# A change to a kernel

A Trainium2 kernel in raw Bass. Each change is traced through the code before it is run; then its result is given, and at the end why.

## The inputs

The reference program's inputs, by name, type and shape:

~~~text
x: float32 [256, 1024]
src: int32 [8192]
dst: int32 [8192]
L0_gnn_W_hh: float32 [2048, 1024]
L0_gnn_b_hh: float32 [1024]
L0_gnn_W_oo: float32 [2048, 1024]
L0_gnn_b_oo: float32 [1024]
L0_gnn_W_ho: float32 [2048, 1024]
L0_gnn_b_ho: float32 [1024]
L0_gnn_W_a: float32 [1024, 1]
L0_gnn_b_a: float32 [1]
L0_gnn_W_hn: float32 [2048, 1024]
L0_gnn_b_hn: float32 [1024]
L0_gnn_W_on: float32 [2048, 1024]
L0_gnn_b_on: float32 [1024]
L1_gnn_W: float32 [1024, 1024]
L1_gnn_a: float32 [1, 2048]
~~~

## The kernel

This version passes the check below. Parts that the changes do not touch are left out, as marked.

~~~python
from contextlib import ExitStack
import concourse.bass as bass
from concourse import mybir
P = 128
N = 256
D = 1024
E = 8192
NH = 64
E_HH, E_OO = 128, 640
E_ST = E_HH + E_OO
E_HO = E - E_ST
JH = E_HO // P
JS = JH // 2
JO = E_OO // P
Q = 64
NC = (N // Q) ** 2
U = 4
NT = -(-(JH + NC - 1) // 2) * 2
LAG = 4
NG = 3
NR = 4
KC = D // P
NS = 4
NB = 4
SLOPE, EPS_L1, EPS_LN = 0.1, 1e-5, 1e-5
BIG = 3.0e38
# ... lines 27 to 31 left out
ALU = mybir.AluOpType
ACT = mybir.ActivationFunctionType
AX = mybir.AxisListType.X
def gnn_two_layers(nc, x, src, dst, W_hh, b_hh, W_oo, b_oo, W_ho, b_ho, W_a, b_a, W_hn, b_hn, W_on, b_on,
                   L1_W, L1_a, out):
    ctx = ExitStack()
    with ctx:
        def sb(name, shape, dt=F32, stack=ctx):
            return stack.enter_context(nc.sbuf_tensor(name, shape, dt))
        def sem(name):
            return ctx.enter_context(nc.semaphore(name))
        x_nat = sb("x_nat", [P, 2, D])
        xT_hi = sb("xT_hi", [P, KC, N], F32R)
# ... lines 45 to 97 left out
        hh_x = sb("hh_x", [P, 2, KC, P], F32, before_halves)
# ... lines 99 to 129 left out
        last = ExitStack()
        PT = sb("PT", [P, 2, N], F32, last)
# ... lines 132 to 134 left out
        x1 = sb("x1", [P, 2, D], F32, last)
        h1 = sb("h1", [P, 2, D], F32, last)
        y1 = sb("y1", [P, 2, D], F32, last)
        y2 = sb("y2", [P, 2, D], F32, last)
        bn_bc = sb("bn_bc", [P, 2, D], F32, last)
        last.close()
        soft = junk[:].bitcast(F32)
        tab_dram = [nc.dram_tensor(f"table{k}_scratch", [N, D], F32, kind="Internal").ap() for k in range(2)]
        key_dram = nc.dram_tensor("key_rows_scratch", [2, NT, P], U8, kind="Internal").ap()
        ps = ctx.enter_context(nc.psum_tensor("ps", [P, 4096], F32))
        G0, G1 = ps[:, 0:2048], ps[:, 2048:4096]
        def flat(T, a=0, b=KC):
            return T[:, a:b, :].rearrange("p c n -> p (c n)")
        def row_of(t):
            return rows[:, t - 1, :] if t <= NR else last_rows[:]
        def bank(b):
            return ps[:, b * 512:(b + 1) * 512]
# ... lines 152 to 163 left out
        biases_in = sem("biases_in")
        w_in = [sem(f"w_in{i}") for i in range(NS)]
        hi_made = sem("hi_made")
        lo_made = sem("lo_made")
        lo_pool = sem("lo_pool")
        chunk_used = sem("chunk_used")
# ... lines 170 to 172 left out
        pe_step = sem("pe_step")
        act_step = sem("act_step")
        dve_step = sem("dve_step")
# ... lines 176 to 182 left out
        gathered = sem("gathered")
# ... lines 184 to 186 left out
        quarter_hi = sem("quarter_hi")
        scattered = sem("scattered")
        both_made = sem("both_made")
        x1_less_one = sem("x1_less_one")
        out_in = sem("out_in")
        stream = [("oo", W_oo, k) for k in range(0, 2 * KC, 2)]
        stream += [("ho", W_ho, k) for k in range(0, KC, 2)]
        stream += [("hh", W_hh, k) for k in range(0, 2 * KC, 2)]
        stream += [("ho", W_ho, k) for k in range(KC, 2 * KC, 2)]
        for k in range(0, 2 * KC, 2):
            stream += [("hn", W_hn, k), ("on", W_on, k)]
        stream += [("l1", L1_W, k) for k in range(0, KC, 2)]
        chunks = [(name, k + i) for name, _, k in stream for i in range(2)]
        END = {"ooA": 8, "ooB": 16, "hoA": 24, "hh": 40, "hoB": 48, "updx": 64, "upd": 80, "h1": 88}
        UX = END["hoB"] + 2 * NB
        def by_pool(n):
            if n < END["hoB"]:
                return False
            if n < UX:
                return True
            return n % 4 == 3
        def split(n):
            return not END["hoA"] <= n < END["hh"]
        def hi_count(n):
            return sum(split(m) for m in range(n + 1))
        def lo_count(n, pool):
            return sum(split(m) and by_pool(m) == pool for m in range(n + 1))
        PE_STAGES = ["xT0", "xT1", "totals", "x_rowsT", "perm0", "perm1", "keysT", "hoB_0", "PT", "zT0", "zT1", "q1",
                     "x1T0", "x1T1", "h_0", "albc", "hp0", "hp1"]
        ACT_STAGES = ["xT0", "xT1", "hh_x", "ooB_out", "D_oo", "D_hh", "counts", "soft0", "soft1", "zT0", "both0", "zT1",
                      "both1", "q0_low", "q1_low", "sd0", "x1_0", "sd1", "x1T0", "x1T1", "h1_0", "h1_1", "lrelu",
                      "exp0", "relu0", "exp1", "relu1", "sd2", "out0", "sd3"]
        DVE_STAGES = ["xT0", "xT1", "tot", "totals", "columns", "ooA_out", "placed0", "placed1", "keys", "hoA_b", "key_u8",
                      "hoA_lo", "hoB_lo", "maxima", "P", "PT", "zT0",
                      "zT1", "var0", "scale0", "var1", "x1_1", "x1T0", "x1T1", "dots0", "al", "dots1", "lr", "ET", "row_sums",
                      "var2", "scale2", "var3", "out1"]
        def pe_at(s):
            return PE_STAGES.index(s) + 1
        def act_at(s):
            return ACT_STAGES.index(s) + 1
        def dve_at(s):
            return DVE_STAGES.index(s) + 1
        block = ctx.enter_context(nc.Block())
        @block.sync
        def _(sp):
            def x_half(k):
                own = slice(k * D // 2, (k + 1) * D // 2)
                sp.dma_start(x_nat[:, :, own], x[:, own].rearrange("(h p) d -> p h d", p=P)).then_inc(x_in[k], 16)
            x_half(0)
            for n, (name, W, k) in enumerate(stream):
                if n >= NS:
                    last_of = 2 * (n - NS) + 1
                    if not split(last_of):
                        sp.wait_ge(chunk_used, last_of + 1)
                    else:
                        sp.wait_ge(lo_made, lo_count(last_of, False))
                    if lo_count(last_of, True):
                        sp.wait_ge(lo_pool, lo_count(last_of, True))
                sp.dma_start(W_raw[:, n % NS, :, :], W[k * P:(k + 2) * P, :].rearrange("(i p) d -> p i d", p=P)) \
                  .then_inc(w_in[n % NS], 16)
                if n == 0:
                    x_half(1)
                if n == NS - 1:
                    sp.dma_start(bias_bc[:, 1, :], b_oo.partition_broadcast(P)).then_inc(biases_in, 16)
                    sp.dma_start(wa_bc[:], W_a.rearrange("d o -> (d o)").partition_broadcast(P)).then_inc(consts_in, 16)
                    sp.dma_start(ba_bc[:], b_a.partition_broadcast(P)).then_inc(consts_in, 16)
                    for k, b in ((0, b_hh), (2, b_ho)):
                        sp.dma_start(bias_bc[:, k, :], b.partition_broadcast(P)).then_inc(biases_in, 16)
            sp.wait_ge(act_step, act_at("out0"))
            sp.dma_start(out[0:P, :], y2[:, 0, :]).then_inc(out_in, 16)
            sp.wait_ge(dve_step, dve_at("out1"))
            sp.dma_start(out[P:N, :], y2[:, 1, :]).then_inc(out_in, 16)
            sp.wait_ge(out_in, 32)
        @block.gpsimd
        def _(pool):
            mine = [0]
            def link(ins):
                mine[0] += 1
                ins.then_inc(pool_done, 1)
                pool.wait_ge(pool_done, mine[0])
# ... lines 267 to 291 left out
            def lows(a, b):
                for n in range(a, b):
                    if by_pool(n):
                        pool.wait_ge(hi_made, hi_count(n))
                        ga.tensor_tensor(W_lo[:, n % NB, :], W_raw[:, n // 2 % NS, n % 2, :],
                                         W_hi[:, n % NB, :].bitcast(F32), ALU.subtract).then_inc(lo_pool, 1)
            def fetch_sources(t):
                pool.indirect_dma_start(row_of(t), None, tab_dram[0], bass.IndirectOffsetOnAxis(st_col[:, 0, t:t + 1], 0)) \
                    .then_inc(sources_in[t - 1], 16)
            def add_targets(t):
                pool.wait_ge(sources_in[t - 1], 16)
                pool.indirect_dma_start(row_of(t), None, tab_dram[1], bass.IndirectOffsetOnAxis(st_col[:, 1, t:t + 1], 0),
                                        compute_op=ALU.add).then_inc(rows_in[t - 1], 16)
# ... lines 305 to 310 left out
            def ends(t):
                if t >= U:
                    pool.wait_ge(scattered, 1 + JO + t - U + 1)
                ga.tensor_scalar(sc_r[:, t % U, :], irow[:, 1:Q + 1], keys[:, t, 0:1], None, ALU.is_equal)
                ga.tensor_scalar(sc_l[:, t % U, 1, :], irow[:, 1:Q + 1], keys[:, t, 1:2], None, ALU.is_equal) \
                  .then_inc(ends_made, 1)
            pool.wait_ge(dve_step, dve_at("key_u8"))
            pool.dma_start(key_dram.rearrange("k t m -> t k m"), key_u8[:]).then_inc(keys_out, 16)
            pool.wait_ge(keys_out, 16)
            for a, b in ((0, 2), (2, NT)):
                pool.dma_start(key_rows[:, :, a * P:b * P],
                               key_dram[:, a:b, :].rearrange("k t m -> k (t m)").partition_broadcast(P)) \
                                   .then_inc(keys_back if a else first_keys_back, 16)
            pool.wait_ge(chunk_used, END["hh"])
            for q in range(2):
                for i, part in enumerate((xT_hi, xT_lo) if q == 0 else (xT_lo, xT_hi)):
                    ga.tensor_copy(x_both[:, :, q, i, :], part[:, :, q * Q:(q + 1) * Q]).then_inc(both_made, 1)
            for t in range(NT):
                ends(t)
                if t % 12 == 8 and t // 12 < NB:
                    lows(END["hoB"] + t // 12, END["hoB"] + t // 12 + 1)
            lows(END["hoB"] + NB, len(chunks))
            pool.wait_ge(pe_step, pe_at("x1T1"))
            ga.tensor_scalar(x1[:], x1[:], -1.0, None, ALU.add).then_inc(x1_less_one, 1)
        @block.scalar
        def _(act):
# ... lines 337 to 344 left out
            def high(n):
                act.wait_ge(w_in[n // 2 % NS], 16 * (n // 2 // NS + 1))
                if END["hh"] <= n < END["hh"] + NB:
                    act.wait_ge(chunk_used, n - END["hh"] + END["hoA"] - NB + 1)
                elif n >= NB:
                    act.wait_ge(chunk_used, n - NB + 1)
                sa.copy(W_hi[:, n % NB, :], W_raw[:, n // 2 % NS, n % 2, :]).then_inc(hi_made, 1)
            def highs(a, b):
                for n in range(a + NB, min(b + NB, len(chunks))):
                    high(n)
            def x_high(k):
                act.wait_ge(pe_step, pe_at(f"xT{k}"))
                sa.copy(flat(xT_hi, 4 * k, 4 * k + 4), G0[:, k * D:(k + 1) * D]).then_inc(act_step, 1)
            def places(k):
                own = slice(k * Q, (k + 1) * Q)
                sa.copy(place_no[:, own, :], irow[:, own].unsqueeze(2).broadcast_to([P, Q, JS])).then_inc(places_made, 1)
            def static_distances(a, b):
                for t in range(a, b):
                    for k in range(2):
                        sa.activation(st_oh[:, k, t, :], irow[:, 0:N], ACT.Abs, bias=st_colf[:, k, t:t + 1], scale=-1.0) \
                          .then_inc(st_dist_made, 1)
            def static_onehots(k):
                act.wait_ge(st_dist_made, 2 * (1 + JO))
                sa.activation(st_oh[:, k, :, :], st_oh[:, k, :, :], ACT.Relu, bias=1.0, scale=-1.0).then_inc(st_oh_made, 1)
# ... lines 369 to 404 left out
            def take_sums(kind, logits, counts):
                for T, b in ((S_log, logits), (S_cnt, counts)):
                    ins = sa.copy(T[:, kind, :, :].rearrange("p h n -> p (h n)"), bank(b))
                ins.then_inc(act_step, 1)
            def table_high(tab, acc, a, b):
                for q in range(a, b):
                    r = (q % 2) * Q
                    sa.copy(tab[0:Q, q, :], acc[r:r + Q, (q // 2) * D:(q // 2 + 1) * D]).then_inc(quarter_hi, 1)
# ... lines 413 to 432 left out
            def distance(j):
                sa.activation(oh_dist[:, j % 2, :, :], key_rows[:, :, 2 * j * P:2 * (j + 1) * P], ACT.Abs,
                              bias=pcol[:, 1:2]).then_inc(dist_made, 1)
            def onehot(j):
                act.wait_ge(dist_made, j + 1)
                if j >= 2:
                    act.wait_ge(gathered, 2 * j - 2)
                sa.activation(oh[:, j % 2, :, :], oh_dist[:, j % 2, :, :], ACT.Relu, bias=1.0, scale=-1.0) \
                  .then_inc(oh_made, 1)
            def scale_ends(t):
                act.wait_ge(ends_made, t + 1)
                act.wait_ge(reduced, t + 1)
                sa.activation(sc_l[:, t % U, 0, :], sc_l[:, t % U, 1, :], ACT.Copy, scale=keys[:, t, 2:3]) \
                  .then_inc(scaled, 1)
# ... lines 447 to 459 left out
            for t in range(NT - 4, NT):
                scale_ends(t)
            act.wait_ge(gathered, NT)
            act.dma_start(bn_bc[0:Q, 0, :], b_hn.partition_broadcast(Q)).then_inc(biases_in, 16)
            act.dma_start(bn_bc[Q:P, 0, :], b_on.partition_broadcast(Q)).then_inc(biases_in, 16)
            act.dma_start(bn_bc[:, 1, :], b_on.partition_broadcast(P)).then_inc(biases_in, 16)
            act.wait_ge(scattered, 1 + JO + NT)
            for q in range(2):
                ins = sa.copy(S_cnt[q * Q:(q + 1) * Q, 2, :, :],
                              G0[Q:P, 0:D].rearrange("p (h q n) -> p q h n", h=2, n=N)[:, q, :, :])
            ins.then_inc(act_step, 1)
            highs(END["hoB"], END["hoB"] + NB)
            act.wait_ge(dve_step, dve_at("maxima"))
            for h in range(2):
                sa.activation(S_log[:, :, h, :], S_log[:, :, h, :], ACT.Exp, bias=small[:, h:h + 1]) \
                    .then_inc(act_step, 1)
            highs(END["hoB"] + NB, UX)
            for s in range(2):
                act.wait_ge(pe_step, pe_at(f"zT{s}"))
                sa.copy(flat(zT_hi, 4 * s, 4 * s + 4), G0[:, 0:D]).then_inc(act_step, 1)
                act.wait_ge(act_step, act_at(f"zT{s}"))
                for q in range(2):
                    ins = sa.copy(z_both[:, 4 * s:4 * s + 4, q, q, :],
                                  zT_hi[:, 4 * s:4 * s + 4, q * Q:(q + 1) * Q])
                ins.then_inc(act_step, 1)
                highs(UX + 2 * s, UX + 2 * s + 2)
            highs(UX + 4, END["upd"] - 2)
            def deviation(h):
                sa.activation(deviations[:, h:h + 1], small[:, 41 + 2 * h:42 + 2 * h], ACT.Sqrt, bias=eps_ln[:, 0:1]) \
                    .then_inc(act_step, 1)
            def warm_up(func, to):
                sa.activation(warm[:, to:to + 1], eps_ln[:, 0:1], func)
            warm_up(ACT.Sqrt, 0)
            act.wait_ge(chunk_used, END["upd"] - 2)
            sa.copy(y2[0:Q, 0, :], G0[Q:P, D:2 * D]).then_inc(act_step, 1)
            act.wait_ge(pe_step, pe_at("q1"))
            sa.copy(y2[Q:P, 0, :], G1[0:Q, 0:D]).then_inc(act_step, 1)
            highs(END["upd"] - 2, END["upd"])
            def normalise_first_half(dest):
                sa.activation(dest, y1[:, 0, :], ACT.Identity, bias=small[:, 10:11], scale=small[:, 8:9]) \
                    .then_inc(act_step, 1)
            act.wait_ge(dve_step, dve_at("var0"))
            deviation(0)
            act.wait_ge(dve_step, dve_at("scale0"))
            normalise_first_half(x1[:, 0, :])
            act.wait_ge(dve_step, dve_at("var1"))
            deviation(1)
            for h in range(2):
                act.wait_ge(pe_step, pe_at(f"x1T{h}"))
                sa.copy(xT_hi[:, :, h * P:(h + 1) * P], G0[:, h * D:(h + 1) * D].rearrange("p (c n) -> p c n", n=P)) \
                    .then_inc(act_step, 1)
            highs(END["upd"], END["h1"])
            warm_up(ACT.Exp, 1)
            for h in range(2):
                act.wait_ge(dve_step, dve_at(f"dots{h}"))
                sa.copy(h1[:, h, :], G1[:, h * D:(h + 1) * D]).then_inc(act_step, 1)
            act.wait_ge(dve_step, dve_at("lr"))
            sa.activation(PT[:], PT[:], ACT.Exp, scale=-1.0).then_inc(act_step, 1)
            act.wait_ge(dve_step, dve_at("row_sums"))
            for h in range(2):
                act.wait_ge(pe_step, pe_at(f"hp{h}"))
                for part, func in ((y2, ACT.Exp), (y1, ACT.Relu)):
                    sa.activation(part[:, h, :], G1[:, h * D:(h + 1) * D], func, scale=small[:, 6 + h:7 + h]) \
# ... lines 523 to 531 left out
        def _(dve):
            v = nc.vector
            mine = [0]
            def link(ins):
                mine[0] += 1
                ins.then_inc(dve_done, 1)
                dve.wait_ge(dve_done, mine[0])
            said = [0]
            def stage(name):
                assert DVE_STAGES[said[0]] == name, name
                said[0] += 1
                v.nop().then_inc(dve_step, 1)
            def low(n):
                if not by_pool(n):
                    dve.wait_ge(hi_made, hi_count(n))
                    v.tensor_tensor(W_lo[:, n % NB, :], W_raw[:, n // 2 % NS, n % 2, :],
                                    W_hi[:, n % NB, :].bitcast(F32), ALU.subtract).then_inc(lo_made, 1)
            def lows(a, b):
                for n in range(a, b):
                    low(n)
            def x_low(k):
                own = (4 * k, 4 * k + 4)
                dve.wait_ge(act_step, act_at(f"xT{k}"))
                link(v.tensor_tensor(flat(xT_lo, *own), G0[:, k * D:(k + 1) * D], flat(xT_hi, *own).bitcast(F32),
                                     ALU.subtract))
                stage(f"xT{k}")
            def tiles_of(s):
                cols = slice(s * JS, (s + 1) * JS)
                link(v.tensor_tensor(tile_oh[:], slot_b[:, 0, cols].unsqueeze(2).broadcast_to([P, JS, NT]),
                                     irow[:, 0:NT].unsqueeze(1).broadcast_to([P, JS, NT]), ALU.is_equal))
            def tile_values(s, k):
                cols = slice(s * JS, (s + 1) * JS)
                link(v.tensor_tensor(tile_val[:, :, k, :], tile_oh[:],
                                     val[:, k, cols].unsqueeze(2).broadcast_to([P, JS, NT]), ALU.mult))
            def positions_of(s):
                cols = slice(s * JS, (s + 1) * JS)
                link(v.tensor_tensor(pos_oh[:], slot_b[:, 1, cols].unsqueeze(1).broadcast_to([P, P, JS]),
                                     place_no[:], ALU.is_equal))
                stage(f"placed{s}")
            def table_out(h):
                link(v.tensor_tensor(tabs[:, 0, h, :], G1[:, h * D:(h + 1) * D], bias_bc[:, 1, :], ALU.add))
# ... lines 573 to 654 left out
            def oo_logit(t):
                dve.wait_ge(rows_in[t - 1], 16)
                link(v.scalar_tensor_tensor(junk[:], row_of(t), 0.0, wa_bc[:], ALU.max, ALU.mult,
                                            accum_out=st_logit[:, t:t + 1]))
            def hh_logit():
                acc = G0[:, 0:D]
                dve.wait_ge(chunk_used, END["hh"])
                link(v.tensor_tensor(acc, acc, bias_bc[:, 0, :], ALU.add))
                link(v.scalar_tensor_tensor(junk[:], acc, 0.0, wa_bc[:], ALU.max, ALU.mult,
                                            accum_out=st_logit[:, 0:1]))
            def split_logits(a, b):
                link(v.tensor_copy(part_b[:, 0, a:b], st_logit[:, a:b]))
                link(v.tensor_copy(part_f[:, 0, a:b], part_b[:, 0, a:b]))
                link(v.tensor_tensor(rest[:, a:b], st_logit[:, a:b], part_f[:, 0, a:b], ALU.subtract))
                link(v.tensor_copy(part_b[:, 1, a:b], rest[:, a:b]))
                link(v.tensor_copy(part_f[:, 1, a:b], part_b[:, 1, a:b]))
                link(v.tensor_tensor(part_f[:, 2, a:b], rest[:, a:b], part_f[:, 1, a:b], ALU.subtract))
            def static_operands(t, nth):
                if nth >= 2:
                    dve.wait_ge(scattered, nth - 1)
                for r in range(3):
                    ins = v.tensor_scalar(st_scr[:, nth % 2, r, :], st_oh[:, 0, t, :], part_f[:, r, t:t + 1], None,
                                          ALU.mult)
                link(ins)
                v.nop().then_inc(st_made, 1)
            def mean_logits(kind):
                Cf, Lf = (T[:, kind, :, :].rearrange("p h n -> p (h n)") for T in (S_cnt, S_log))
                link(v.tensor_scalar(soft, Cf, 1.0, None, ALU.max))
                link(v.reciprocal(soft, soft))
                link(v.tensor_tensor(Lf, Lf, soft, ALU.mult))
                link(v.tensor_scalar(soft, Cf, 0.0, -BIG, ALU.is_equal, ALU.mult))
                link(v.scalar_tensor_tensor(Lf, Lf, ba_bc[:, 0:1], soft, ALU.add, ALU.add))
            def add_bias(acc, k):
                for h in range(2):
                    link(v.tensor_tensor(acc[:, h * D:(h + 1) * D], acc[:, h * D:(h + 1) * D], bias_bc[:, k, :],
                                         ALU.add))
            def low_quarter(tab, acc, before, a, b):
                for q in range(a, b):
                    r = (q % 2) * Q
                    dve.wait_ge(quarter_hi, before + q + 1)
                    link(v.tensor_tensor(tab[Q:P, q, :], acc[r:r + Q, (q // 2) * D:(q // 2 + 1) * D],
                                         tab[0:Q, q, :].bitcast(F32), ALU.subtract))
# ... lines 697 to 727 left out
            def reduce_tile(t):
                acc = ps[:, (1 + t % NG) * D:(2 + t % NG) * D]
                dve.wait_ge(gathered, t + 1)
                v.scalar_tensor_tensor(acc, acc, 0.0, wa_bc[:], ALU.max, ALU.mult,
                                       accum_out=keys[:, t, 2:3]).then_inc(reduced, 1)
# ... lines 733 to 744 left out
            for h in range(2):
                dve.wait_ge(act_step, act_at(f"soft{h}"))
                link(v.tensor_tensor(S_log[:, :, h, :], S_log[:, :, h, :], S_cnt[:, :, h, :], ALU.mult))
                link(v.tensor_tensor(S_log[:, 0, h, :], S_log[:, 0, h, :], S_log[:, 1, h, :], ALU.add))
# ... lines 749 to 755 left out
            stage("P")
            dve.wait_ge(pe_step, pe_at("PT"))
            link(v.tensor_copy(PT[:].rearrange("p h n -> p (h n)"), bank(0)))
            stage("PT")
            lows(UX, UX + NB)
            for s in range(2):
                dve.wait_ge(act_step, act_at(f"zT{s}"))
                own = (4 * s, 4 * s + 4)
                link(v.tensor_tensor(flat(zT_lo, *own), G0[:, 0:D], flat(zT_hi, *own).bitcast(F32), ALU.subtract))
                for q in range(2):
                    of = (slice(None), slice(*own), slice(q * Q, (q + 1) * Q))
                    link(v.tensor_copy(z_both[:, slice(*own), q, 1 - q, :], zT_lo[of]))
                dve.wait_ge(act_step, act_at(f"both{s}"))
                stage(f"zT{s}")
                lows(UX + NB + 2 * s, UX + NB + 2 * s + 2)
            link(v.tensor_tensor(S_cnt[:, 0, :, :], S_cnt[:, 0, :, :], S_cnt[:, 1, :, :], ALU.add))
            link(v.tensor_tensor(S_cnt[:, 0, :, :], S_cnt[:, 0, :, :], S_cnt[:, 2, :, :], ALU.add))
            lows(UX + NB + 4, END["upd"] + NB - 2)
            def statistics(h):
                for g in range(2):
                    link(v.bn_stats(small[:, 16 + 12 * h + 6 * g:22 + 12 * h + 6 * g], y1[:, h, g * 512:(g + 1) * 512]))
                link(v.bn_aggr(small[:, 40 + 2 * h:42 + 2 * h], small[:, 16 + 12 * h:28 + 12 * h]))
            def first_half_scale(deviation):
                dve.wait_ge(act_step, act_at(deviation))
                link(v.reciprocal(small[:, 8:9], deviations[:, 0:1]))
                link(v.tensor_scalar(small[:, 10:11], small[:, 40:41], small[:, 8:9], -1.0, ALU.mult, ALU.mult))
            def normalise_second_half(dest, deviation):
                dve.wait_ge(act_step, act_at(deviation))
                link(v.reciprocal(small[:, 9:10], deviations[:, 1:2]))
                link(v.tensor_scalar(dest, y1[:, 1, :], small[:, 42:43], small[:, 9:10], ALU.subtract, ALU.mult))
            dve.wait_ge(biases_in, 128)
            for q, acc in ((0, G0[:, D:2 * D]), (1, G1[:, 0:D])):
                own = slice(q * Q, (q + 1) * Q)
                dve.wait_ge(act_step, act_at(f"q{q}_low"))
                link(v.tensor_tensor(y2[own, 0, :], y2[own, 0, :], bn_bc[own, 0, :], ALU.add))
                link(v.tensor_tensor(y1[own, 0, :], y2[own, 0, :], acc[own, :], ALU.add))
            link(v.scalar_tensor_tensor(y1[:, 0, :], y1[:, 0, :], 0.0, x_nat[:, 0, :], ALU.max, ALU.add))
            statistics(0)
            stage("var0")
            dve.wait_ge(chunk_used, END["upd"])
            link(v.tensor_tensor(y1[:, 1, :], G1[:, D:2 * D], bn_bc[:, 1, :], ALU.add))
            first_half_scale("sd0")
            stage("scale0")
            link(v.scalar_tensor_tensor(y1[:, 1, :], y1[:, 1, :], 0.0, x_nat[:, 1, :], ALU.max, ALU.add))
            statistics(1)
            stage("var1")
            normalise_second_half(x1[:, 1, :], "sd1")
            stage("x1_1")
            lows(END["upd"] + NB - 2, END["upd"] + NB)
            for h in range(2):
                dve.wait_ge(act_step, act_at(f"x1T{h}"))
                own = slice(h * P, (h + 1) * P)
                link(v.tensor_tensor(xT_lo[:, :, own], G0[:, h * D:(h + 1) * D].rearrange("p (c n) -> p c n", n=P),
                                     xT_hi[:, :, own].bitcast(F32), ALU.subtract))
                stage(f"x1T{h}")
            lows(END["upd"] + NB, END["h1"])
            dve.wait_ge(biases_in, 80)
            for h, k in ((0, 0), (0, 1), (1, 0), (1, 1)):
                if h == 0:
                    dve.wait_ge(pe_step, pe_at("h_0"))
                else:
                    dve.wait_ge(chunk_used, END["h1"])
                link(v.scalar_tensor_tensor(y1[:, h, :], G1[:, h * D:(h + 1) * D], 1.0, bias_bc[:, k, :],
                                            ALU.mult, ALU.mult, accum_out=small[:, 12 + 2 * k + h:13 + 2 * k + h]))
                if k == 0:
                    link(v.tensor_scalar(y2[:, 0, h * P:(h + 1) * P], ident[:], small[:, 12 + h:13 + h], None,
                                         ALU.mult))
                if (h, k) == (1, 0):
                    stage("al")
                if k == 1:
                    stage(f"dots{h}")
            dve.wait_ge(pe_step, pe_at("albc"))
            for h in range(2):
                link(v.tensor_scalar(PT[:, h, :], G0[:, 0:N], small[:, 14 + h:15 + h], None, ALU.add))
            link(v.scalar_tensor_tensor(PT[:], PT[:], SLOPE, PT[:], ALU.mult, ALU.max))
            stage("lr")
            dve.wait_ge(act_step, act_at("lrelu"))
            link(v.tensor_tensor(PT[:], PT[:], S_cnt[:, 0, :, :], ALU.mult))
            stage("ET")
            dve.wait_ge(pe_step, pe_at("hp0"))
            link(v.tensor_scalar(small[:, 4:6], G0[:, 512:1024].rearrange("p (h n) -> p h n", h=2)[:, :, 0],
                                 EPS_L1, None, ALU.add))
# ... lines 838 to 840 left out
            for h in range(2):
                dve.wait_ge(act_step, act_at(f"exp{h}"))
                link(v.scalar_tensor_tensor(y2[:, h, :], y2[:, h, :], 1.0, x1[:, h, :], ALU.min, ALU.add))
                dve.wait_ge(act_step, act_at(f"relu{h}"))
# ... lines 845 to 853 left out
        def _(pe):
            mm = nc.tensor.matmul
            said = [0]
            def stage(ins, name):
                assert PE_STAGES[said[0]] == name, name
                said[0] += 1
                ins.then_inc(pe_step, 1)
            def split_chunk(n):
                pe.wait_ge(lo_pool if by_pool(n) else lo_made, lo_count(n, by_pool(n)))
                return W_hi[:, n % NB, :], W_lo[:, n % NB, :]
            def dense(a, b, acc, hi, lo, blocks, first, end):
                for n in range(a, b):
                    W1, W0 = split_chunk(n)
                    for m in range(blocks):
                        for x_part, W_parts in ((hi, (W1, W0)), (lo, (W1,))):
                            for f in range(0, D, 512):
                                for W in W_parts:
                                    ins = mm(acc[:, m * D + f:m * D + f + 512], x_part(n - first, m), W[:, f:f + 512],
                                             start=(n == first and x_part is hi and W is W1),
                                             stop=(n == end - 1 and x_part is lo))
                    ins.then_inc(chunk_used, 1)
            def x_dense(a, b, acc, first=None, end=None):
                dense(a, b, acc, lambda c, m: xT_hi[:, c, m * P:(m + 1) * P],
                      lambda c, m: xT_lo[:, c, m * P:(m + 1) * P], 2, a if first is None else first,
                      b if end is None else end)
            def block_by_block(g, acc, first, features, first_block):
                for m in range(2):
                    if features:
                        pe.wait_ge(dve_step, dve_at(f"{features}{m}"))
                    for n in range(g, g + NB):
                        W1, W0 = split_chunk(n)
                        c, nodes = n - first, slice(m * P, (m + 1) * P)
                        for part, Ws in ((xT_hi, (W1, W0)), (xT_lo, (W1,))):
                            for f in range(0, D, 512):
                                for W in Ws:
                                    ins = mm(acc[:, m * D + f:m * D + f + 512], part[:, c, nodes], W[:, f:f + 512],
                                             start=(c == 0 and part is xT_hi and W is W1),
                                             stop=(c == KC - 1 and part is xT_lo))
                        if m == 1:
                            ins.then_inc(chunk_used, 1)
                    if m == 0 and first_block:
                        stage(ins, first_block)
            def open_bank(b):
                mm(bank(b), zero_b[0:1, 0:P], zero_b[0:1, :], start=True, stop=False, skip_group_check=True)
            def transpose_x(k):
                pe.wait_ge(x_in[k], 16)
                for c in range(4 * k, 4 * k + 4):
                    for h in range(2):
                        ins = nc.tensor.transpose(G0[:, c * N + h * P:c * N + (h + 1) * P],
                                                  x_nat[:, h, c * P:(c + 1) * P], ident[:])
                stage(ins, f"xT{k}")
            def hh_dense(a, b):
                for n in range(a, b):
                    k, c = (n - END["hoA"]) // KC, n % KC
                    pe.wait_ge(w_in[n // 2 % NS], 16 * (n // 2 // NS + 1))
                    for f in range(0, D, 512):
                        ins = mm(G0[:, f:f + 512], hh_x[:, k, c, :], W_raw[:, n // 2 % NS, n % 2, f:f + 512],
                                 start=(n == END["hoA"]), stop=(n == END["hh"] - 1))
                    ins.then_inc(chunk_used, 1)
            def perm(s):
                pe.wait_ge(dve_step, dve_at(f"placed{s}"))
                for j in range(JS):
                    ins = mm(bank(2)[:, 0:2 * NT], pos_oh[:, :, j], tile_val[:, j, :, :].rearrange("p k t -> p (k t)"),
                             start=(s == 0 and j == 0), stop=(s == 1 and j == JS - 1), skip_group_check=True)
                stage(ins, f"perm{s}")
# ... lines 919 to 975 left out
            def load(t):
                return nc.values_load_multi_w_load_instructions(
                    steer[0:1, t, :], engines=(mybir.EngineType.PE,), min_val=0, max_val=3 * D,
                    skip_runtime_bounds_check_because="columns by their making")[1]
# ... lines 980 to 990 left out
            def scatter(t, column):
                pe.wait_ge(scaled, t + 1)
                ins = mm(G0[:, bass.ds(column.with_bounds(min_val=0, max_val=15 * Q), Q)],
                         sc_l[:, t % U, :, :].rearrange("p r n -> p (r n)"), sc_r[:, t % U, :],
                         start=False, stop=False, skip_group_check=True)
                ins.then_inc(scattered, 1)
# ... lines 997 to 1001 left out
            def update(a, b):
                for n in range(a, b):
                    name, k = chunks[n]
                    (hi, lo, both), c = ((xT_hi, xT_lo, x_both), (zT_hi, zT_lo, z_both))[k // KC], k % KC
                    W1, W0 = split_chunk(n)
                    first, final = k == 0, k == 2 * KC - 1
                    if n == END["hoB"] + 2:
                        pe.wait_ge(reduced, NT)
                    q = 0 if name == "hn" else 1
                    acc = ps[:, (2 + 2 * q) * 512:(4 + 2 * q) * 512]
                    for f in range(0, D, 512):
                        for W in (W1, W0):
                            ins = mm(acc[:, f:f + 512], both[:, c, q, :, :].rearrange("p k n -> p (k n)"),
                                     W[:, f:f + 512], start=first and W is W1, stop=final and W is W0)
                    if n == END["upd"] - 1:
                        stage(ins, "q1")
                    if q == 1:
                        for part, Ws in ((hi, (W1, W0)), (lo, (W1,))):
                            for f in range(0, D, 512):
                                for W in Ws:
                                    ins = mm(G1[:, D + f:D + f + 512], part[:, c, P:N], W[:, f:f + 512],
                                             start=first and part is hi and W is W1, stop=final and part is lo)
                    ins.then_inc(chunk_used, 1)
# ... lines 1025 to 1035 left out
            stage(ins, "PT")
            pe.wait_ge(dve_step, dve_at("PT"))
            for s in range(2):
                if s == 1:
                    pe.wait_ge(dve_step, dve_at("zT0"))
                for c in range(4):
                    for hs in range(2):
                        d = 4 * s + c
                        ins = mm(G0[:, c * N:(c + 1) * N], x_nat[:, hs, d * P:(d + 1) * P], PT[:, hs, :],
                                 start=(hs == 0), stop=(hs == 1))
                stage(ins, f"zT{s}")
                update(UX + 2 * s, UX + 2 * s + 2)
            update(UX + 4, END["updx"])
            pe.wait_ge(dve_step, dve_at("zT1"))
            update(END["updx"], END["upd"])
            for h in range(2):
                if h == 0:
                    pe.wait_ge(act_step, act_at("x1_0"))
                else:
                    pe.wait_ge(dve_step, dve_at("x1_1"))
                for c in range(KC):
                    ins = nc.tensor.transpose(G0[:, h * D + c * P:h * D + (c + 1) * P], x1[:, h, c * P:(c + 1) * P],
                                              ident[:])
                stage(ins, f"x1T{h}")
            for g in range(END["upd"], END["h1"], NB):
                block_by_block(g, G1, END["upd"], "x1T", "h_0" if g + NB == END["h1"] else None)
            pe.wait_ge(dve_step, dve_at("al"))
            stage(mm(G0[:, 0:N], ones_f[:], y2[:, 0, 0:N], start=True, stop=True), "albc")
            pe.wait_ge(dve_step, dve_at("ET"))
            pe.wait_ge(act_step, act_at("h1_1"))
            for hs in range(2):
                for hd in range(2):
                    mm(G0[:, 512 + hs * N:512 + hs * N + 1], PT[:, hd, hs * P:(hs + 1) * P], ones_f[:, 0:1],
# ... lines 1069 to 1075 left out
_INS = ['x', 'src', 'dst', 'L0_gnn_W_hh', 'L0_gnn_b_hh', 'L0_gnn_W_oo', 'L0_gnn_b_oo', 'L0_gnn_W_ho', 'L0_gnn_b_ho',
        'L0_gnn_W_a', 'L0_gnn_b_a', 'L0_gnn_W_hn', 'L0_gnn_b_hn', 'L0_gnn_W_on', 'L0_gnn_b_on', 'L1_gnn_W', 'L1_gnn_a']
def kernel(**inputs):
# ... lines 1079 to 1084 left out
    for name in _INS:
        a = _np.ascontiguousarray(inputs[name])
        arrays[f"in_{name}_dram"] = a
        args.append(nc.dram_tensor(f"in_{name}_dram", a.shape, _mybir.dt.from_np(a.dtype), kind="ExternalInput").ap())
    args.append(nc.dram_tensor("out_0_dram", (N, D), F32, kind="ExternalOutput").ap())
# ... lines 1090 to 1093 left out
~~~

## The check

Each version is built for the chip and then run in the instruction-level simulator with its race detector on. The run must end, and the outputs must be finite and agree with the reference within bounds. A version can fail by a data race, a semaphore race, a deadlock, NaN or inf, wrong values, a read of memory that it has not written, or a refusal by the build. The simulator fills memory that was never written with NaN and refuses most reads of bytes that still belong to an earlier tile.

## Change 1, to the kernel above

~~~diff
--- before.py
+++ after.py
@@ -136,8 +136,11 @@
         h1 = sb("h1", [P, 2, D], F32, last)
         y1 = sb("y1", [P, 2, D], F32, last)
         y2 = sb("y2", [P, 2, D], F32, last)
-        bn_bc = sb("bn_bc", [P, 2, D], F32, last)
+        bn_parts = sb("bn_parts", [Q, 2, D], F32R, last)
+        pick_f = sb("pick_f", [Q, P + Q], F32, last)
+        pick = sb("pick", [Q, P + Q], F32R, last)
         last.close()
+        bn_rows = y1[0:Q]
         soft = junk[:].bitcast(F32)
         tab_dram = [nc.dram_tensor(f"table{k}_scratch", [N, D], F32, kind="Internal").ap() for k in range(2)]
         key_dram = nc.dram_tensor("key_rows_scratch", [2, NT, P], U8, kind="Internal").ap()
@@ -187,17 +190,19 @@
         quarter_hi = sem("quarter_hi")
         scattered = sem("scattered")
         both_made = sem("both_made")
+        pick_made = sem("pick_made")
         x1_less_one = sem("x1_less_one")
         out_in = sem("out_in")
         stream = [("oo", W_oo, k) for k in range(0, 2 * KC, 2)]
         stream += [("ho", W_ho, k) for k in range(0, KC, 2)]
         stream += [("hh", W_hh, k) for k in range(0, 2 * KC, 2)]
         stream += [("ho", W_ho, k) for k in range(KC, 2 * KC, 2)]
-        for k in range(0, 2 * KC, 2):
-            stream += [("hn", W_hn, k), ("on", W_on, k)]
+        update_order = [("hn", 0), ("on", 0), ("hn", 2), ("on", 2), ("hn", 4), ("on", 4), ("hn", 6), ("hn", 8), ("on", 6),
+                        ("hn", 10), ("on", 8), ("hn", 12), ("on", 10), ("hn", 14), ("on", 12), ("on", 14)]
+        stream += [(name, W_hn if name == "hn" else W_on, k) for name, k in update_order]
         stream += [("l1", L1_W, k) for k in range(0, KC, 2)]
         chunks = [(name, k + i) for name, _, k in stream for i in range(2)]
-        END = {"ooA": 8, "ooB": 16, "hoA": 24, "hh": 40, "hoB": 48, "updx": 64, "upd": 80, "h1": 88}
+        END = {"ooA": 8, "ooB": 16, "hoA": 24, "hh": 40, "hoB": 48, "hn": 76, "upd": 80, "h1": 88}
         UX = END["hoB"] + 2 * NB
         def by_pool(n):
             if n < END["hoB"]:
@@ -212,13 +217,13 @@
         def lo_count(n, pool):
             return sum(split(m) and by_pool(m) == pool for m in range(n + 1))
         PE_STAGES = ["xT0", "xT1", "totals", "x_rowsT", "perm0", "perm1", "keysT", "hoB_0", "PT", "zT0", "zT1", "q1",
-                     "x1T0", "x1T1", "h_0", "albc", "hp0", "hp1"]
-        ACT_STAGES = ["xT0", "xT1", "hh_x", "ooB_out", "D_oo", "D_hh", "counts", "soft0", "soft1", "zT0", "both0", "zT1",
-                      "both1", "q0_low", "q1_low", "sd0", "x1_0", "sd1", "x1T0", "x1T1", "h1_0", "h1_1", "lrelu",
+                     "x1T1", "x1T0", "h_1", "albc", "hp0", "hp1"]
+        ACT_STAGES = ["xT0", "xT1", "hh_x", "ooB_out", "D_oo", "D_hh", "counts", "parts", "soft0", "soft1", "zT0", "both0", "zT1",
+                      "both1", "q0_low", "q1_low", "sd1", "x1T1", "sd0", "x1_0", "x1T0", "h1_1", "h1_0", "lrelu",
                       "exp0", "relu0", "exp1", "relu1", "sd2", "out0", "sd3"]
         DVE_STAGES = ["xT0", "xT1", "tot", "totals", "columns", "ooA_out", "placed0", "placed1", "keys", "hoA_b", "key_u8",
-                      "hoA_lo", "hoB_lo", "maxima", "P", "PT", "zT0",
-                      "zT1", "var0", "scale0", "var1", "x1_1", "x1T0", "x1T1", "dots0", "al", "dots1", "lr", "ET", "row_sums",
+                      "hoA_lo", "hoB_lo", "maxima", "P", "PT", "parts", "zT0",
+                      "zT1", "var1", "x1_1", "var0", "x1T1", "scale0", "x1T0", "dots1", "al", "dots0", "lr", "ET", "row_sums",
                       "var2", "scale2", "var3", "out1"]
         def pe_at(s):
             return PE_STAGES.index(s) + 1
@@ -329,8 +334,13 @@
                 ends(t)
                 if t % 12 == 8 and t // 12 < NB:
                     lows(END["hoB"] + t // 12, END["hoB"] + t // 12 + 1)
+            pool.wait_ge(gathered, NT)
+            link(ga.memset(pick_f[:], 0.0))
+            for r in (0, Q // 2):
+                link(ga.memset(pick_f[r:r + 1, 0:P], 1.0))
+            ga.nop().then_inc(pick_made, 1)
             lows(END["hoB"] + NB, len(chunks))
-            pool.wait_ge(pe_step, pe_at("x1T1"))
+            pool.wait_ge(pe_step, pe_at("x1T0"))
             ga.tensor_scalar(x1[:], x1[:], -1.0, None, ALU.add).then_inc(x1_less_one, 1)
         @block.scalar
         def _(act):
@@ -460,15 +470,18 @@
             for t in range(NT - 4, NT):
                 scale_ends(t)
             act.wait_ge(gathered, NT)
-            act.dma_start(bn_bc[0:Q, 0, :], b_hn.partition_broadcast(Q)).then_inc(biases_in, 16)
-            act.dma_start(bn_bc[Q:P, 0, :], b_on.partition_broadcast(Q)).then_inc(biases_in, 16)
-            act.dma_start(bn_bc[:, 1, :], b_on.partition_broadcast(P)).then_inc(biases_in, 16)
+            for k, b in enumerate((b_hn, b_on)):
+                act.dma_start(bn_rows[:, k, :], b.partition_broadcast(Q)).then_inc(biases_in, 16)
             act.wait_ge(scattered, 1 + JO + NT)
             for q in range(2):
                 ins = sa.copy(S_cnt[q * Q:(q + 1) * Q, 2, :, :],
                               G0[Q:P, 0:D].rearrange("p (h q n) -> p q h n", h=2, n=N)[:, q, :, :])
             ins.then_inc(act_step, 1)
             highs(END["hoB"], END["hoB"] + NB)
+            act.wait_ge(pick_made, 1)
+            sa.copy(pick[:], pick_f[:])
+            act.wait_ge(biases_in, 112)
+            sa.copy(bn_parts[:], bn_rows).then_inc(act_step, 1)
             act.wait_ge(dve_step, dve_at("maxima"))
             for h in range(2):
                 sa.activation(S_log[:, :, h, :], S_log[:, :, h, :], ACT.Exp, bias=small[:, h:h + 1]) \
@@ -483,34 +496,37 @@
                                   zT_hi[:, 4 * s:4 * s + 4, q * Q:(q + 1) * Q])
                 ins.then_inc(act_step, 1)
                 highs(UX + 2 * s, UX + 2 * s + 2)
-            highs(UX + 4, END["upd"] - 2)
+            highs(UX + 4, END["hn"])
             def deviation(h):
                 sa.activation(deviations[:, h:h + 1], small[:, 41 + 2 * h:42 + 2 * h], ACT.Sqrt, bias=eps_ln[:, 0:1]) \
                     .then_inc(act_step, 1)
             def warm_up(func, to):
                 sa.activation(warm[:, to:to + 1], eps_ln[:, 0:1], func)
             warm_up(ACT.Sqrt, 0)
-            act.wait_ge(chunk_used, END["upd"] - 2)
+            act.wait_ge(chunk_used, END["hn"])
             sa.copy(y2[0:Q, 0, :], G0[Q:P, D:2 * D]).then_inc(act_step, 1)
+            highs(END["hn"], END["upd"] - 1)
             act.wait_ge(pe_step, pe_at("q1"))
             sa.copy(y2[Q:P, 0, :], G1[0:Q, 0:D]).then_inc(act_step, 1)
-            highs(END["upd"] - 2, END["upd"])
+            highs(END["upd"] - 1, END["upd"])
             def normalise_first_half(dest):
                 sa.activation(dest, y1[:, 0, :], ACT.Identity, bias=small[:, 10:11], scale=small[:, 8:9]) \
                     .then_inc(act_step, 1)
+            def x1_high(h):
+                act.wait_ge(pe_step, pe_at(f"x1T{h}"))
+                sa.copy(xT_hi[:, :, h * P:(h + 1) * P], G0[:, h * D:(h + 1) * D].rearrange("p (c n) -> p c n", n=P)) \
+                    .then_inc(act_step, 1)
+            act.wait_ge(dve_step, dve_at("var1"))
+            deviation(1)
+            x1_high(1)
             act.wait_ge(dve_step, dve_at("var0"))
             deviation(0)
             act.wait_ge(dve_step, dve_at("scale0"))
             normalise_first_half(x1[:, 0, :])
-            act.wait_ge(dve_step, dve_at("var1"))
-            deviation(1)
-            for h in range(2):
-                act.wait_ge(pe_step, pe_at(f"x1T{h}"))
-                sa.copy(xT_hi[:, :, h * P:(h + 1) * P], G0[:, h * D:(h + 1) * D].rearrange("p (c n) -> p c n", n=P)) \
-                    .then_inc(act_step, 1)
+            x1_high(0)
             highs(END["upd"], END["h1"])
             warm_up(ACT.Exp, 1)
-            for h in range(2):
+            for h in (1, 0):
                 act.wait_ge(dve_step, dve_at(f"dots{h}"))
                 sa.copy(h1[:, h, :], G1[:, h * D:(h + 1) * D]).then_inc(act_step, 1)
             act.wait_ge(dve_step, dve_at("lr"))
@@ -758,6 +774,9 @@
             link(v.tensor_copy(PT[:].rearrange("p h n -> p (h n)"), bank(0)))
             stage("PT")
             lows(UX, UX + NB)
+            dve.wait_ge(act_step, act_at("parts"))
+            link(v.tensor_tensor(bn_parts[Q // 2:Q], bn_rows[Q // 2:Q], bn_parts[Q // 2:Q].bitcast(F32), ALU.subtract))
+            stage("parts")
             for s in range(2):
                 dve.wait_ge(act_step, act_at(f"zT{s}"))
                 own = (4 * s, 4 * s + 4)
@@ -770,7 +789,7 @@
                 lows(UX + NB + 2 * s, UX + NB + 2 * s + 2)
             link(v.tensor_tensor(S_cnt[:, 0, :, :], S_cnt[:, 0, :, :], S_cnt[:, 1, :, :], ALU.add))
             link(v.tensor_tensor(S_cnt[:, 0, :, :], S_cnt[:, 0, :, :], S_cnt[:, 2, :, :], ALU.add))
-            lows(UX + NB + 4, END["upd"] + NB - 2)
+            lows(UX + NB + 4, END["upd"])
             def statistics(h):
                 for g in range(2):
                     link(v.bn_stats(small[:, 16 + 12 * h + 6 * g:22 + 12 * h + 6 * g], y1[:, h, g * 512:(g + 1) * 512]))
@@ -783,36 +802,37 @@
                 dve.wait_ge(act_step, act_at(deviation))
                 link(v.reciprocal(small[:, 9:10], deviations[:, 1:2]))
                 link(v.tensor_scalar(dest, y1[:, 1, :], small[:, 42:43], small[:, 9:10], ALU.subtract, ALU.mult))
-            dve.wait_ge(biases_in, 128)
-            for q, acc in ((0, G0[:, D:2 * D]), (1, G1[:, 0:D])):
-                own = slice(q * Q, (q + 1) * Q)
-                dve.wait_ge(act_step, act_at(f"q{q}_low"))
-                link(v.tensor_tensor(y2[own, 0, :], y2[own, 0, :], bn_bc[own, 0, :], ALU.add))
-                link(v.tensor_tensor(y1[own, 0, :], y2[own, 0, :], acc[own, :], ALU.add))
-            link(v.scalar_tensor_tensor(y1[:, 0, :], y1[:, 0, :], 0.0, x_nat[:, 0, :], ALU.max, ALU.add))
+            dve.wait_ge(act_step, act_at("q0_low"))
+            link(v.tensor_tensor(G0[0:Q, D:2 * D], G0[0:Q, D:2 * D], y2[0:Q, 0, :], ALU.add))
+            link(v.scalar_tensor_tensor(y1[0:Q, 0, :], G0[0:Q, D:2 * D], 0.0, x_nat[0:Q, 0, :], ALU.max, ALU.add))
+            lows(END["upd"], END["upd"] + NB - 1)
+            dve.wait_ge(chunk_used, END["upd"])
+            link(v.scalar_tensor_tensor(y1[:, 1, :], G1[:, D:2 * D], 0.0, x_nat[:, 1, :], ALU.max, ALU.add))
+            statistics(1)
+            stage("var1")
+            dve.wait_ge(act_step, act_at("q1_low"))
+            link(v.tensor_tensor(G1[Q:P, 0:D], G1[Q:P, 0:D], y2[Q:P, 0, :], ALU.add))
+            normalise_second_half(x1[:, 1, :], "sd1")
+            stage("x1_1")
+            link(v.scalar_tensor_tensor(y1[Q:P, 0, :], G1[Q:P, 0:D], 0.0, x_nat[Q:P, 0, :], ALU.max, ALU.add))
             statistics(0)
             stage("var0")
-            dve.wait_ge(chunk_used, END["upd"])
-            link(v.tensor_tensor(y1[:, 1, :], G1[:, D:2 * D], bn_bc[:, 1, :], ALU.add))
-            first_half_scale("sd0")
-            stage("scale0")
-            link(v.scalar_tensor_tensor(y1[:, 1, :], y1[:, 1, :], 0.0, x_nat[:, 1, :], ALU.max, ALU.add))
-            statistics(1)
-            stage("var1")
-            normalise_second_half(x1[:, 1, :], "sd1")
-            stage("x1_1")
-            lows(END["upd"] + NB - 2, END["upd"] + NB)
-            for h in range(2):
+            def x1_low(h):
                 dve.wait_ge(act_step, act_at(f"x1T{h}"))
                 own = slice(h * P, (h + 1) * P)
                 link(v.tensor_tensor(xT_lo[:, :, own], G0[:, h * D:(h + 1) * D].rearrange("p (c n) -> p c n", n=P),
                                      xT_hi[:, :, own].bitcast(F32), ALU.subtract))
                 stage(f"x1T{h}")
+            x1_low(1)
+            first_half_scale("sd0")
+            stage("scale0")
+            lows(END["upd"] + NB - 1, END["upd"] + NB)
+            x1_low(0)
             lows(END["upd"] + NB, END["h1"])
             dve.wait_ge(biases_in, 80)
-            for h, k in ((0, 0), (0, 1), (1, 0), (1, 1)):
-                if h == 0:
-                    dve.wait_ge(pe_step, pe_at("h_0"))
+            for h, k in ((1, 0), (1, 1), (0, 0), (0, 1)):
+                if h == 1:
+                    dve.wait_ge(pe_step, pe_at("h_1"))
                 else:
                     dve.wait_ge(chunk_used, END["h1"])
                 link(v.scalar_tensor_tensor(y1[:, h, :], G1[:, h * D:(h + 1) * D], 1.0, bias_bc[:, k, :],
@@ -820,7 +840,7 @@
                 if k == 0:
                     link(v.tensor_scalar(y2[:, 0, h * P:(h + 1) * P], ident[:], small[:, 12 + h:13 + h], None,
                                          ALU.mult))
-                if (h, k) == (1, 0):
+                if (h, k) == (0, 0):
                     stage("al")
                 if k == 1:
                     stage(f"dots{h}")
@@ -876,8 +896,8 @@
                 dense(a, b, acc, lambda c, m: xT_hi[:, c, m * P:(m + 1) * P],
                       lambda c, m: xT_lo[:, c, m * P:(m + 1) * P], 2, a if first is None else first,
                       b if end is None else end)
-            def block_by_block(g, acc, first, features, first_block):
-                for m in range(2):
+            def block_by_block(g, acc, first, features, first_block, blocks=(0, 1), between=None):
+                for m in blocks:
                     if features:
                         pe.wait_ge(dve_step, dve_at(f"{features}{m}"))
                     for n in range(g, g + NB):
@@ -889,9 +909,11 @@
                                     ins = mm(acc[:, m * D + f:m * D + f + 512], part[:, c, nodes], W[:, f:f + 512],
                                              start=(c == 0 and part is xT_hi and W is W1),
                                              stop=(c == KC - 1 and part is xT_lo))
-                        if m == 1:
+                        if m == blocks[1]:
                             ins.then_inc(chunk_used, 1)
-                    if m == 0 and first_block:
+                        elif between and n == g + 1:
+                            between()
+                    if m == blocks[0] and first_block:
                         stage(ins, first_block)
             def open_bank(b):
                 mm(bank(b), zero_b[0:1, 0:P], zero_b[0:1, :], start=True, stop=False, skip_group_check=True)
@@ -1045,10 +1067,17 @@
                                  start=(hs == 0), stop=(hs == 1))
                 stage(ins, f"zT{s}")
                 update(UX + 2 * s, UX + 2 * s + 2)
-            update(UX + 4, END["updx"])
+                if s == 1:
+                    pe.wait_ge(dve_step, dve_at("parts"))
+                    for acc, k, columns in ((G0[:, D:2 * D], 0, slice(Q, Q + P)), (G1[:, 0:D], 1, slice(Q, Q + P)),
+                                            (G1[:, D:2 * D], 1, slice(0, P))):
+                        for f in range(0, D, 512):
+                            mm(acc[:, f:f + 512], pick[:, columns], bn_parts[:, k, f:f + 512], start=False, stop=False,
+                               skip_group_check=True)
+            update(UX + 4, 70)
             pe.wait_ge(dve_step, dve_at("zT1"))
-            update(END["updx"], END["upd"])
-            for h in range(2):
+            update(70, END["upd"])
+            def transpose_x1(h):
                 if h == 0:
                     pe.wait_ge(act_step, act_at("x1_0"))
                 else:
@@ -1057,12 +1086,14 @@
                     ins = nc.tensor.transpose(G0[:, h * D + c * P:h * D + (c + 1) * P], x1[:, h, c * P:(c + 1) * P],
                                               ident[:])
                 stage(ins, f"x1T{h}")
+            transpose_x1(1)
             for g in range(END["upd"], END["h1"], NB):
-                block_by_block(g, G1, END["upd"], "x1T", "h_0" if g + NB == END["h1"] else None)
+                block_by_block(g, G1, END["upd"], "x1T", "h_1" if g + NB == END["h1"] else None, (1, 0),
+                               (lambda: transpose_x1(0)) if g == END["upd"] else None)
             pe.wait_ge(dve_step, dve_at("al"))
             stage(mm(G0[:, 0:N], ones_f[:], y2[:, 0, 0:N], start=True, stop=True), "albc")
             pe.wait_ge(dve_step, dve_at("ET"))
-            pe.wait_ge(act_step, act_at("h1_1"))
+            pe.wait_ge(act_step, act_at("h1_0"))
             for hs in range(2):
                 for hd in range(2):
                     mm(G0[:, 512 + hs * N:512 + hs * N + 1], PT[:, hd, hs * P:(hs + 1) * P], ones_f[:, 0:1],
~~~

### Trace

1. The diff, in order.
   - SBUF overlay `last`: `bn_bc` (8192 B per partition) goes. `bn_parts` (8192 B), `pick_f` and `pick` (768 B each) come, and `bn_rows` is `y1[0:Q]`.
   - Semaphore `pick_made`; new order of hn/on chunks; `END["hn"]` replaces `"updx"`; the stage lists are reordered.
   - Pool builds `pick_f` and waits for `x1T0` rather than `x1T1`.
   - ACT: two bias DMAs, copies into `pick` and `bn_parts`, then half 1 before half 0.
   - DVE: low bias part, sums in PSUM, half 1 first.
   - PE: bias matmuls, the `zT1` wait moved to chunk 70, `block_by_block` with `blocks` and `between`, a final wait on `h1_0`.

2. Chunk order. UX = 48+8 = 56. By pairs: hn0 48-49, on0 50-51, hn2 52, on2 54, hn4 56, on4 58, hn6 60, hn8 62, on6 64, hn10 66, on8 68, hn12 70, on10 72, hn14 74-75, on12 76, on14 78-79. So hn ends at 75, and `chunk_used` ≥ 76 means hn is complete. Total: 16+8+16+8+32+8 = 88 chunks.

3. Does PE read z too early? `update(UX + 4, 70)` precedes the wait on `zT1` and holds hn8, 9, 10, 11 and on8, 9, which are z columns c = 0..3. Those belong to s = 0. The s = 1 trip began with `pe.wait_ge(dve_step, dve_at("zT0"))`, and DVE's zT0 stage follows its wait on `both0`. Chunk 70 (c = 4) comes after the `zT1` wait. No early read.

4. Bias arithmetic. `pick_f` is zero except rows 0 and 32, columns 0:128. `bn_parts` rows 0-31 hold the rounded bias, rows 32-63 the remainder. Row 0 plus row 32 gives the bias. `slice(Q, Q + P)` is columns 64..191: ones for outputs 0-63, zeros for 64-127. For hn, output rows 0-63 hold the high product and the low rows are added later, so the bias enters once. For on in G1[0:D], x_both q = 1 is (lo, hi); rows 0-63 go to `y2[Q:P, 0, :]` and are added to G1[64:128], once again. `slice(0, P)` covers all rows of G1[D:2D]. The unpicked rows are finite, so zero times them is zero.

5. Do these matmuls with `start=False` accumulate? Chunk 48 starts G0[D:2D], chunk 50 starts both G1 halves, and the bias matmuls come after chunk 59 on the same queue. Per the Trainium skill's PSUM page, a matmul without `first_mm` adds where the bit is set, and those starts set it. The later chunks use `start=first`, false for k > 0. Operands are both F32R on partitions 0-63, 512 columns in one bank. The accumulation holds.

6. Who writes `pick` and `bn_parts` first? Pool waits `gathered` NT, links each memset, then the nop raises `pick_made`. ACT waits for it, copies `pick`, waits `biases_in` 112, copies `bn_parts` and raises act_step "parts". DVE waits for that, subtracts rows 32-63 (a legal start partition, same quadrant for inputs and output), and stages "parts"; PE waits for that. The `pick` copy carries no increment, but it precedes the counted copy on ACT, which the skill's PSUM page calls strict FIFO.

7. Is 112 reachable? The old total was 128 with three bn DMAs, so 80 came before; now 80 + 32 = 112. SP's three are printed; the other two are in lines left out. They cannot follow on ACT after line 522, since the old DVE wait on 128 stood before stages ACT needed to get there. The later `biases_in` 80 is already covered through "parts". Pool's path to `pick_made` needs ends and lows 48..51, none of which depend on ACT after that point. No cycle.

8. `y1` as bias staging. Its last reads as `bn_rows` are the ACT copy and the DVE subtract. DVE's first write, `y1[0:Q, 0, :]`, follows both. Earlier tensors under `y1`, `pick_f` and `pick` lie in left-out lines; the DMA and memset wait for `gathered` NT as the `bn_bc` DMA did. That is not decided by printed code. Growth is 1536 B.

9. Tail of the update, for deadlock. ACT's `highs(60, 76)` makes 64..79; high(79) needs chunk_used 76, which needs lows through 75. DVE's `lows(64, 80)` supplies the non-pool ones, pool 67, 71, 75. ACT then copies G0[64:128], and `highs(76, 79)` makes 80..82, needing chunk_used 77..79. DVE meanwhile waits q0_low, then low(80..82); ACT needs nothing from DVE there beyond lows already issued. high(83) needs chunk_used 80 and comes after q1. This closes.

10. Bank sharing. q0_low reads banks 2-3 when hn is finished, while chunks 76-79 write only banks 4-7. DVE's add in G0[0:64, D:2D] follows q0_low. ACT's q1_low reads banks 4-5 while PE finishes banks 6-7. DVE reads banks 6-7 after chunk_used 80, and writes G1[64:128, 0:D] after q1_low. The vector ops each have one PSUM tensor input, with fp32 output. PE's `transpose_x1(1)` writes banks 2-3 only after `x1_1`, behind DVE's reads. Closed.

11. Stage order. DVE emits var1, x1_1, var0, x1T1, scale0, x1T0, dots1, al, dots0: as listed. ACT emits q0_low, q1_low, sd1, x1T1, sd0, x1_0, x1T0, h1_1, h1_0: as listed. PE: x1T1, x1T0 (from `between`), h_1. "parts" stands after "counts" on ACT and before "zT0" on DVE, as issued.

12. Could `between` hang? In g = 80, m = 1, after chunk 81, PE waits x1_0. That needs scale0, which needs DVE's x1_low(1), ACT's x1T1 copy and PE's x1T1, already issued. sd0 needs var0, staged before x1_low(1). Chunk 83's low is pool's. Then m = 0 waits DVE x1T0, fed by ACT and PE x1T0. chunk_used rises in m = 0 = `blocks[1]`; highs 84..87 need 81..84, issued after x1_high(0). All advance. `transpose_x1(0)` uses banks 0-1, outside the open group in banks 6-7.

13. Overwrites. x1_high(0) writes nodes 0-127 of `xT_hi` while PE reads 128-255: disjoint. m = 1 writes G1[D:2D] after DVE's x1T1, m = 0 writes G1[0:D] after x1T0, behind DVE's reads at var1 and var0. Pool's x1 change waits for x1T0, the second transpose. `al` is staged once both y2 parts are written; PE's final products wait h1_0, the last reader of G1. `y1[:, 0]` is rewritten after ACT's x1T0, behind its x1_0 read.

14. Weighing: no printed line yields a fault. The riskiest new access is the early bias DMA into `y1`, shared with unseen earlier tensors; `act.wait_ge(gathered, NT)` and, against later reuse, the "parts" wait close what is visible. The forecast is a pass, with the overlay as the remaining doubt.

Verdict before the run: it passes the check (chance of passing: 77 in 100).

### Result

The version passed the check. It also gave the right result on a Trainium2 chip.

## Why change 1 passed

A near version failed with a data race:

~~~text
RaceCondition: Serialization hazard (Pool instruction with Q7 core 0 writing SBUF partitions 32-47 then Pool instruction with Q7 core 2 writing SBUF partitions 32-47): the earlier instruction is Pool instruction #193 and engine Pool is only synchronized with Pool instructions through #191 when the current instruction issues; two Q7 cores both reading, or both writing, the same 16 SBUF partitions at the same time can corrupt data and hang the Pool engine (seen on trn2 hardware). Make the Pool engine wait for the earlier instruction's completion before it issues the current one.
Earlier instruction:
[cut]
~~~

From that version to this one:

~~~diff
--- before.py
+++ after.py
@@ -338,5 +338,6 @@
             link(ga.memset(pick_f[:], 0.0))
             for r in (0, Q // 2):
-                ga.memset(pick_f[r:r + 1, 0:P], 1.0).then_inc(pick_made, 1)
+                link(ga.memset(pick_f[r:r + 1, 0:P], 1.0))
+            ga.nop().then_inc(pick_made, 1)
             lows(END["hoB"] + NB, len(chunks))
             pool.wait_ge(pe_step, pe_at("x1T0"))
@@ -478,5 +479,5 @@
             ins.then_inc(act_step, 1)
             highs(END["hoB"], END["hoB"] + NB)
-            act.wait_ge(pick_made, 2)
+            act.wait_ge(pick_made, 1)
             sa.copy(pick[:], pick_f[:])
             act.wait_ge(biases_in, 112)
~~~

The place where this could most easily have broken is Pool's building of `pick_f`. `ga.memset(pick_f[r:r + 1, 0:P], 1.0)` with r = 32 starts at partition 32. Q7 cores are counted from the operand's start partition, so core 0 writes the group 32-47. The next Pool compute instruction, from `lows(END["hoB"] + NB, len(chunks))`, writes `W_lo` from partition 0, and there core 2 owns 32-47.

The GPSIMD page states that consecutive Pool instructions are not a barrier between Q7 cores. The message adds the deciding rule: two cores writing the same 16 partitions need a wait between them.

The near version gave the row memsets only `.then_inc(pick_made, 1)`, a signal to ACT and not a wait on Pool. Its message has core 0, then core 2, writing 32-47, with Pool synchronized only through #191. The pair is likely the r = 32 memset and the first `W_lo` subtraction. That subtraction's `hi_made` wait does not help, because ACT makes high(52) to high(55) before it waits on `pick_made`.

Here `link(...)` increments `pool_done` and makes Pool wait for each memset. `ga.nop().then_inc(pick_made, 1)` then signals only after both have completed, which matches `act.wait_ge(pick_made, 1)`.

The trace in hindsight. Step 6 came closest to the deciding line: it noted that Pool "links each memset", but used this only to show that `pick_f` is written before ACT reads it. No step tested core 0 against core 2 on partitions 32-47, so the riskiest point went unexamined; step 14 named the `y1` DMA instead.

Steps 9 and 12 carry the deadlock argument, and their counts recompute. Step 7 inferred two bias DMAs in left-out lines, and step 8 left the earlier tensors under `y1` open; the pass settles both for the simulator.

To carry over. When a change adds a Pool instruction that starts at a partition other than 0, compare which Q7 core owns each 16-partition group in it and in its Pool neighbours, and look for a wait by Pool itself on its completion; a semaphore raised for another engine is not that wait.
